# A change to a kernel

A Trainium2 kernel in raw Bass for eight cores. Each change is traced through the code before it is run; then its result is given, and at the end why.

## The inputs

From the reference program:

~~~python
kernel_name = 'mk_seq_preln_d1_jaxref_1024_db268a'
def setup_inputs(seed: int = 0):
    np.random.seed(seed)
    _w = jnp.asarray
    def _L0_attn_setup():
        import jax, jax.numpy as jnp
        import numpy as np
        NUM_HEADS = 1
        LN_EPS = 1e-05
        key = jax.random.key(seed)
        ks = jax.random.split(key, 4)
        B, L, D = (8, 4096, 1024)
        x = jax.random.normal(ks[0], (B, L, D), dtype=jnp.float32)
        qkv_w = jax.random.normal(ks[1], (3 * D, D), dtype=jnp.float32) * np.float32(np.sqrt(1.0 / D))
        qkv_b = jnp.zeros((3 * D,), dtype=jnp.float32)
        proj_w = jax.random.normal(ks[2], (D, D), dtype=jnp.float32) * np.float32(np.sqrt(1.0 / D))
        proj_b = jnp.zeros((D,), dtype=jnp.float32)
        return {'x': x, 'norm_w': jnp.ones((D,), dtype=jnp.float32), 'norm_b': jnp.zeros((D,), dtype=jnp.float32), 'qkv_w': qkv_w, 'qkv_b': qkv_b, 'proj_w': proj_w, 'proj_b': proj_b}
    _L0_attn_in = _L0_attn_setup()
    def _L0_ffn_setup():
        import jax, jax.numpy as jnp
        import numpy as np
        MANT_BITS = 8
        _PWL_X = jnp.linspace(-4.0, 4.0, 33, dtype=jnp.float32)
        _PWL_Y = 0.5 * _PWL_X * (1.0 + jax.lax.erf(_PWL_X / jnp.sqrt(jnp.float32(2.0))))
        def float2fix(x, mantissa_bits):
            s = jnp.float32(2.0 ** mantissa_bits)
            q = jnp.round(x * s) / s
            return x + jax.lax.stop_gradient(q - x)
        def pwlin_gelu_basic(x, mantissa_bits_in, mantissa_bits_out):
            xq = float2fix(x, mantissa_bits_in)
            y = jnp.interp(xq, _PWL_X, _PWL_Y)
            y = jnp.where(xq > 4.0, xq, jnp.where(xq < -4.0, jnp.float32(0.0), y))
            return float2fix(y, mantissa_bits_out)
        key = jax.random.key(seed)
        k_x, k_w1, k_b1, k_w2, k_b2 = jax.random.split(key, 5)
        dim, ff_dim = (1024, 4096)
        B, S = (32, 512)
        sc1 = 1.0 / np.sqrt(dim)
        sc2 = 1.0 / np.sqrt(ff_dim)
        return {'x': jax.random.normal(k_x, (B, S, dim), dtype=jnp.float32), 'w1': jax.random.uniform(k_w1, (dim, ff_dim), jnp.float32, -sc1, sc1), 'b1': jax.random.uniform(k_b1, (ff_dim,), jnp.float32, -sc1, sc1), 'w2': jax.random.uniform(k_w2, (ff_dim, dim), jnp.float32, -sc2, sc2), 'b2': jax.random.uniform(k_b2, (dim,), jnp.float32, -sc2, sc2)}
    _L0_ffn_in = _L0_ffn_setup()
    _d = {
        "L0_attn_x": _L0_attn_in["x"],
        "L0_attn_norm_w": _L0_attn_in["norm_w"],
        "L0_attn_norm_b": _L0_attn_in["norm_b"],
        "L0_attn_qkv_w": _L0_attn_in["qkv_w"],
        "L0_attn_qkv_b": _L0_attn_in["qkv_b"],
        "L0_attn_proj_w": _L0_attn_in["proj_w"],
        "L0_attn_proj_b": _L0_attn_in["proj_b"],
        "L0_ffn_w1": _L0_ffn_in["w1"],
        "L0_ffn_b1": _L0_ffn_in["b1"],
        "L0_ffn_w2": _L0_ffn_in["w2"],
        "L0_ffn_b2": _L0_ffn_in["b2"],
    }
    _x0 = _d["L0_attn_x"]
    _d["L0_attn_x"] = jax.random.normal(jax.random.fold_in(jax.random.key(seed), 1), (16, 2048, 1024), dtype=_x0.dtype)
    del _x0
    return _d
~~~

## The kernel

This version passes the check below. Parts that the changes do not touch are left out, as marked.

~~~python
import contextlib
import numpy as np
import ml_dtypes
import concourse.bass as bass
import concourse.mybir as mybir
from concourse.bass_utils import run_bass_kernel_spmd
F32 = mybir.dt.float32
BF16 = mybir.dt.bfloat16
I32 = mybir.dt.int32
AF = mybir.ActivationFunctionType
ALU = mybir.AluOpType
AX = mybir.AxisListType
T = 4096
TB = 2048
NB = 16
D = 1024
FF = 4096
NF = 32
LAG = 5
N_TOKENS = [[24], [25, 26], [27], [28, 29], [30], [31], [], [], []]
NX = 4
SCALE = float(np.float32(1.0) / np.float32(np.sqrt(np.float32(2048.0))))
EPS = 1e-5
BASE = 1152
CAP = 229344
OFF_Z = BASE
OFF_WQ = OFF_Z + 32768
OFF_WK = OFF_WQ + 16384
OFF_P = OFF_WK + 16384
OFF_GW = OFF_P + 16384
OFF_WV = OFF_GW + 16384
OFF_TM = OFF_WV + 16384
OFF_ZT = OFF_TM + 16384
OFF_N = OFF_ZT + 32768
OFF_EZ = OFF_N + 16384
OFF_RING = OFF_EZ + 4096
OFF_RB = OFF_RING + 6 * 4096
OFF_NW = OFF_RB + 4096
OFF_ROWS = OFF_NW + 4096
OFF_BVR = OFF_ROWS + 4096
OFF_SMALL = OFF_BVR + 2048
DTB = {F32: 4, BF16: 2, I32: 4}
LO = [0, 1, 2, 3]
HI = [4, 5, 6, 7]
XB = [LO, HI]
YB = [HI, LO]
G_GROUPS = [(0, 512, 1024, 0, 0), (1, 640, 1024, 1, 0), (7, 896, 1024, 1, 384), (2, 768, 1024, 2, 0),
            (6, 768, 1024, 2, 256), (3, 896, 1024, 3, 0), (5, 640, 1024, 3, 128), (3, 384, 896, 4, 0),
            (2, 256, 768, 5, 0), (4, 512, 1024, 6, 0), (1, 128, 640, 7, 0), (0, 0, 512, 8, 0)]
G_BANK = [[0, 1, 2, 3, 6, 5, 7, 4, 0], [2, 3, 1, 2, 3, 0, 1, 2, 3]]
G_ORDER = [0, 1, 2, 3, 4, 5, 6, 9, 7, 8, 10, 11]
G_SLOTS = [[0], [1, 2], [3, 4], [5, 6], [7], [8], [9], [10], [11]]
OUT0_SLOTS = {0: [0, 1], 1: [2], 2: [3], 3: [4], 4: [5], 6: [6], 7: [7], 8: [8]}
TR_PLACE = {7: (1, 0), 6: (2, 0), 5: (3, 0), 4: (0, 0), 3: (0, 512), 2: (3, 640), 1: (2, 768)}
RING_UNITS = ([("T", 0, k) for k in range(8)] + [("X", 1, t) for t in range(16)]
# ... lines 56 to 59 left out
UNIT = {unit: u for u, unit in enumerate(RING_UNITS)}
def h_bank(n):
    return 4 + (n % 4 if n < 32 else n % 2)
def build_program():
    nc = bass.Bass("TRN2", target_bir_lowering=False, dynamic_dma_scratch_size=1024)
    def din(name, shape, dtype=F32):
        return nc.dram_tensor(name, shape, dtype, kind="ExternalInput").ap()
    xs = din("xs", [T, D])
    xt_h = din("xt_h", [2, D, TB])
    wq_h = din("wq_h", [4, 128, 2048])
    wk_h = din("wk_h", [4, 128, 2048])
    wv_h = din("wv_h", [4, 128, 2048])
    p_h = din("p_h", [4, 128, 2048])
# ... lines 73 to 83 left out
    ys = nc.dram_tensor("ys", [T, D], F32, kind="ExternalOutput").ap()
    mscr = nc.dram_tensor("mscr", [2, TB], F32, kind="Internal").ap()
    z2scr = nc.dram_tensor("z2scr", [T, D], BF16, kind="Internal").ap()
    x1scr = nc.dram_tensor("x1scr", [T, D], F32, kind="Internal").ap()
    with contextlib.ExitStack() as stack:
        E = stack.enter_context
        def sb(name, shape, dtype, off):
            need = DTB[dtype]
            for s_ in shape[1:]:
                need *= s_
            assert off + need <= CAP, (name, off, need)
            return nc.alloc_sbuf_tensor_at(name, list(shape), dtype, offset=off)
        Z = sb("Z", [128, 16, 1024], BF16, OFF_Z)
        wq = sb("wq", [128, 8, 1024], BF16, OFF_WQ)
# ... lines 98 to 115 left out
        xin = [sb(f"xin{i}", [128, 1024], F32, xin_off[i]) for i in range(16)]
# ... lines 117 to 138 left out
        def small(name, shape, dtype=F32):
            need = DTB[dtype]
            for s_ in shape[1:]:
                need *= s_
            off = small_next[0]
            small_next[0] = off + (need + 31) // 32 * 32
            return sb(name, shape, dtype, off)
# ... lines 146 to 154 left out
        mv = small("mv", [128, 32, 2])
        sd = small("sd", [128, 32])
        sr = small("sr", [128, 32])
        nms = small("nms", [128, 32])
# ... lines 159 to 176 left out
        ceps2 = small("ceps2", [128, 1])
        c025 = small("c025", [128, 1])
        ones = small("ones", [128, 1])
        warm = small("warm", [128, 1])
        pf = E(nc.psum_tensor("pf", [128, 4096], F32))
        def bank(i, n=512, off=0):
            return pf[:, 512 * i + off:512 * i + off + n]
        def bank16(i):
            return pf[:, 512 * i:512 * (i + 1)].bitcast(BF16)
        names = ["d_const", "d_nwb", "d_nbb", "d_rows", "d_pb", "d_b2", "d_ms", "d_w2b", "d_half",
                 "pe_g", "pe_mt", "pe_tr", "pe_t1", "pe_sum", "pe_mv", "pe_s", "pe_m", "pe_n", "pe_rb", "pe_out",
                 "pe_h", "pe_y", "pe_o",
                 "v_set", "v_z", "v_mt", "v_bn", "v_st", "v_sr", "v_nms", "v_ap", "v_a12", "v_g", "v_t1", "v_sc", "v_col", "v_rows",
                 "v_max", "v_mb", "v_bv", "v_bvs", "v_bvr", "v_rc", "v_m", "v_n", "v_rb",
                 "v_x1", "v_bn2", "v_st2", "v_sr2", "v_bits", "v_ar", "v_d", "v_mul", "v_h", "v_u", "v_o",
                 "a_sd", "a_z", "a_sdx", "a_tr", "a_t1", "a_exp", "a_w", "a_m", "a_n", "a_tl", "a_sd2",
                 "a_z2", "a_k", "a_g", "a_i",
                 "g_acc", "g_ms", "g_nms2", "g_zt", "g_rb", "g_d", "g_b2"]
        S = {n: E(nc.semaphore(n)) for n in names}
        d_ring = [E(nc.semaphore(f"d_ring{i}")) for i in range(6)]
        d_x1st = [E(nc.semaphore(f"d_x1st{i}")) for i in range(4)]
        d_z2st = [E(nc.semaphore(f"d_z2st{i}")) for i in range(2)]
        d_z2cm = [E(nc.semaphore(f"d_z2cm{i}")) for i in range(2)]
        d_xh = [E(nc.semaphore(f"d_xh{i}")) for i in range(NX)]
        d_out = [E(nc.semaphore(f"d_out{i}")) for i in range(NX)]
        d_xin = [E(nc.semaphore(f"d_xin{i}")) for i in range(16)]
        d_mrow = [E(nc.semaphore(f"d_mrow{i}")) for i in range(4)]
        d_wq = [E(nc.semaphore(f"d_wq{i}")) for i in range(2)]
        d_wk = [E(nc.semaphore(f"d_wk{i}")) for i in range(2)]
        d_wv = [E(nc.semaphore(f"d_wv{i}")) for i in range(2)]
        d_p = [E(nc.semaphore(f"d_p{i}")) for i in range(2)]
        d_w1 = [E(nc.semaphore(f"d_w1{i}")) for i in range(8)]
        d_w2a = [E(nc.semaphore(f"d_w2a{i}")) for i in range(8)]
        def landed(eng, u):
            eng.wait_ge(d_ring[u % 6], 16 * (u // 6 + 1))
        def sync_program(s):
            def wait_slot(u):
                kind, b, i = RING_UNITS[u - 6]
                if kind == "T":
                    s.wait_ge(S["g_zt"], 16 * b + i + 1)
                elif kind == "X":
                    s.wait_ge(S["a_z"], 16 + i + 1)
                else:
                    s.wait_ge(S["a_tl"], 16 * b + i + 1)
            def load(u):
                if u >= 6:
                    wait_slot(u)
                kind, b, i = RING_UNITS[u]
                if kind == "T":
                    src = xt_h[b][128 * (i % 8):128 * (i % 8 + 1), 1024 * (i // 8):1024 * (i // 8 + 1)]
                else:
                    src = x_tile(16 * b + i)
                s.dma_start(out=ring[u % 6][:], in_=src).then_inc(d_ring[u % 6], 16)
            def store_means(b):
                s.wait_ge(S["v_mt"], b + 1)
                s.dma_start(out=mscr[b].rearrange("(t p) -> t p", p=128), in_=mt[:]).then_inc(S["d_ms"], 16)
            def load_mean_row(b, h):
                s.wait_ge(S["d_ms"], 16 * (b + 1))
                s.dma_start(out=mrow[2 * b + h][:],
                            in_=mscr[b, 1024 * h:1024 * (h + 1)].partition_broadcast(128)
                            ).then_inc(d_mrow[2 * b + h], 16)
            def load_bias_rows():
                s.dma_start(out=bqk[0:2, :], in_=bq2_h).then_inc(S["d_rows"], 16)
                s.dma_start(out=bqk[32:34, :], in_=bk2_h).then_inc(S["d_rows"], 16)
            def load_z2cm(c, js=range(8)):
                for j in js:
                    s.dma_start(out=z2cm[c % 2][:, j, :],
                                in_=z2scr[512 * c:512 * (c + 1), 128 * j:128 * (j + 1)],
                                transpose=True).then_inc(d_z2cm[c % 2], 16)
            def x_tile(g):
                return xs[128 * g:128 * (g + 1), :]
            s.dma_start(out=xin[0][:, 0:512], in_=xs[0:128, 0:512]).then_inc(d_xin[0], 16)
            s.dma_start(out=xin[0][:, 512:1024], in_=xs[0:128, 512:1024]).then_inc(S["d_half"], 16)
            for t in range(1, 16):
                s.dma_start(out=xin[t][:], in_=x_tile(t)).then_inc(d_xin[t], 16)
            s.dma_start(out=nwb[:], in_=nwb_h).then_inc(S["d_nwb"], 16)
            for dst, src in ((ident[:], ident_h), (cols[:], cols_h), (c2[:], c2_h)):
                s.dma_start(out=dst, in_=src).then_inc(S["d_const"], 16)
            s.wait_ge(d_wv[0], 32)
            s.dma_start(out=nbb[:], in_=nbb_h).then_inc(S["d_nbb"], 16)
            load_bias_rows()
            store_means(0)
            s.dma_start(out=rbb[:], in_=pbb_h).then_inc(S["d_pb"], 16)
            load_mean_row(0, 0)
            for u in range(UNIT["X", 1, 6]):
# ... lines 262 to 266 left out
            def store_z2(g):
                s.wait_ge(S["a_z2"], g + 1)
                s.dma_start(out=z2scr[128 * g:128 * (g + 1), :], in_=z2b[g % 2][:]).then_inc(d_z2st[g % 2], 16)
# ... lines 270 to 293 left out
            s.wait_ge(S["v_x1"], 16)
            s.dma_start(out=rbb[:], in_=pbb_h).then_inc(S["d_pb"], 16)
            for u in range(UNIT["T", 1, 6], UNIT["O", 1, 6]):
                load(u)
# ... lines 298 to 304 left out
            s.wait_ge(S["g_rb"], 32)
            s.dma_start(out=b2b[:], in_=b2b_h).then_inc(S["d_b2"], 16)
            s.wait_ge(S["a_tl"], 32)
            for i in range(4):
# ... lines 309 to 311 left out
            def half_tile(ap, c, k):
                r = 128 * (4 * c + k % 4)
                return ap[r:r + 128, 512 * (k // 4):512 * (k // 4 + 1)]
            def load_half(n):
                if n >= NX:
                    s.wait_ge(d_out[n % NX], 16 * (n // NX))
                s.dma_start(out=xh[n % NX][:], in_=half_tile(x1scr, n // 8, n % 8)).then_inc(d_xh[n % NX], 16)
# ... lines 319 to 332 left out
        def tensor_program(t):
            def g_mm(b, idx, tile, start, stop):
                row, c0, c1, gb_, off = G_GROUPS[idx]
                first = off == 0
                return t.matmul(bank(G_BANK[b][gb_], c1 - c0, off), Z[:, tile, 128 * row:128 * (row + 1)],
                                Z[:, tile, c0:c1], start=start, stop=stop, skip_group_check=not first)
            def transposes(b, j):
                if j == 7 or b == 1:
                    t.wait_ge(S["d_const"], 48)
                bk, off = TR_PLACE[j]
                out = bank16(bk)
                for i in range(j):
                    mm = t.transpose(out[:, off + 128 * i:off + 128 * (i + 1)], gm[:, i, 128 * j:128 * (j + 1)],
                                     ident[:])
                mm.then_inc(S["pe_tr"], 1)
            def col_sums(b, bk):
                t.wait_ge(S["g_acc"], 15 * (b + 1))
                for j in range(8):
                    mm = t.matmul(bank(bk, 1, j), acc[:, 128 * j:128 * (j + 1)], ones[:], start=True, stop=True)
                mm.then_inc(S["pe_sum"], 1)
            def mean_rows(b):
                t.wait_ge(S["g_ms"], 5 * (b + 1))
                for i in range(3):
                    mm = t.matmul(pf[0:16, 256:384], mpart[:, i, :], ident[:], start=(i == 0), stop=(i == 2),
                                  skip_group_check=True)
                mm.then_inc(S["pe_mt"], 1)
            def t1_tile(b, i):
                h, d = i // 8, 7 - i % 8 if b == 0 else i % 8
                if b == 0 and h == 0 and d < 7:
                    t.wait_ge(S["a_tr"], 7 - d)
                if i >= 4:
                    q = i - 4
                    t.wait_ge(S["v_t1"] if q % 2 else S["a_t1"], 8 * b + q // 2 + 1)
                for j in range(8):
                    if b == 0 and h == 0 and d == 7:
                        t.wait_ge(d_wq[j // 4], 32)
                    mm = t.matmul(bank(YB[b][3 - i % 4]), gm[:, j, 128 * d:128 * (d + 1)],
                                  wq[:, j, 512 * h:512 * (h + 1)], start=(j == 0), stop=(j == 7))
                mm.then_inc(S["pe_t1"], 1)
            def matvecs(b):
                t.wait_ge(S["v_col"], b + 1)
                o = 512 * XB[b][0]
                for j in range(8):
                    if b == 0 and j % 4 == 0:
                        t.wait_ge(d_wk[j // 4], 32)
                    for h in range(2):
                        t.matmul(pf[32 * h:32 * h + 2, o:o + 512], colq[:, j, :], wq[:, j, 512 * h:512 * (h + 1)],
# ... lines 380 to 401 left out
            def wait_m(b, i):
                t.wait_ge(S["v_m"] if i % 2 else S["a_m"], 8 * b + i // 2 + 1)
# ... lines 404 to 422 left out
            def wait_n_slot(b, s):
                if s in (8, 9):
                    t.wait_ge(S["v_rb"], 2 * b + s - 7)
                else:
                    j = s if s < 8 else s - 2
                    t.wait_ge(S["v_n"] if j % 2 else S["a_n"], 8 * b + j // 2 + 1)
            def n_stage(b):
# ... lines 430 to 432 left out
                for kt in range(8):
                    if b == 0 and kt % 4 == 0:
                        t.wait_ge(d_wv[kt // 4], 32)
                    wait_m(b, 2 * kt)
                    wait_m(b, 2 * kt + 1)
# ... lines 438 to 559 left out
            def w1_col(ft, j):
                o = 512 * (j % 2) + 128 * (ft % 4)
                return slice(o, o + 128)
            HALF1_BANKS = [6, 7]
            def y_tile(c, ft, tt):
                q, r = ft // 8, ft % 8
                return yt[:, r, q, tt, :] if c % 2 == 0 else yt[:, r, tt, q, :]
            def ffn1(c, ft):
                n = 32 * c + ft
                if n >= 34:
                    t.wait_ge(S["a_k"], n - 1)
                elif n >= 4:
                    t.wait_ge(S["a_k"], n - 3)
                if c == 0 and ft % 4 == 0:
                    t.wait_ge(d_w1[ft // 4], 32)
                for j in range(8):
                    mm = t.matmul(bank(h_bank(n)), w1[:, 4 * (ft // 4) + j // 2, w1_col(ft, j)],
                                  z2cm[c % 2][:, j, :], start=(j == 0), stop=(j == 7))
                mm.then_inc(S["pe_h"], 1)
# ... lines 579 to 590 left out
            def second_half(c, tt, r):
# ... lines 592 to 598 left out
                if c == 0 and tt == 0 and r == 0:
                    t.wait_ge(S["d_w2b"], 128)
                if tt == 0:
                    t.wait_ge(S["a_i"], 32 * c + 24 + r + 1)
# ... lines 603 to 639 left out
        def vector_program(v):
# ... lines 641 to 644 left out
            def stats(g):
                if g < 16:
                    v.wait_ge(d_xin[g], 16)
                    src = xin[g]
                else:
                    u = UNIT["X", 1, g - 16]
                    landed(v, u)
                    src = ring[u % 6]
                if g >= 2:
                    v.wait_ge(S["v_st"], g - 1)
                for h in range(2):
                    if g == 0 and h == 1:
                        v.wait_ge(S["d_half"], 16)
                    v.bn_stats(out=bn[g % 2][:, h, :], in_=src[:, 512 * h:512 * (h + 1)]
                               ).then_inc(S["v_bn"], 1)
                v.wait_ge(S["v_bn"], 2 * g + 2)
                v.bn_aggr(out=mv[:, g, :], in_=bn[g % 2][:]).then_inc(S["v_st"], 1)
            def finish_stats(g):
                v.wait_ge(S["a_sd"], g + 1)
                v.reciprocal(out=sr[:, g:g + 1], in_=sd[:, g:g + 1]).then_inc(S["v_sr"], 1)
                v.wait_ge(S["v_sr"], g + 1)
                v.tensor_scalar(out=nms[:, g:g + 1], in0=mv[:, g, 0:1], scalar1=sr[:, g:g + 1], scalar2=-1.0,
                                op0=ALU.mult, op1=ALU.mult).then_inc(S["v_nms"], 1)
            def mean_evict(b):
                v.wait_ge(S["pe_mt"], b + 1)
                if b == 1:
                    v.wait_ge(S["d_ms"], 16)
                v.tensor_copy(out=mt[:], in_=pf[0:16, 256:384]).then_inc(S["v_mt"], 1)
            def residual_scales(b):
                o = slice(16 * b, 16 * (b + 1))
                v.wait_ge(S["a_sdx"], b + 1)
                v.reciprocal(out=sx[:, o], in_=sdx[:, o]).then_inc(S["v_ap"], 1)
                v.wait_ge(S["v_ap"], b + 1)
                v.tensor_scalar(out=A1[:, o], in0=sx[:, o], scalar1=1.0, scalar2=None, op0=ALU.add)
                v.scalar_tensor_tensor(out=A2[:, o], in0=mv[:, o, 0], scalar=-1.0, in1=sx[:, o],
                                       op0=ALU.mult, op1=ALU.mult).then_inc(S["v_a12"], 1)
            def gram_evict(b, idx):
                row, c0, c1, gb_, off = G_GROUPS[idx]
                v.scalar_tensor_tensor(out=gm[:, row, c0:c1], in0=bank(G_BANK[b][gb_], c1 - c0, off),
                                       scalar=nwc[:, row:row + 1], in1=nwb[:, c0:c1],
                                       op0=ALU.mult, op1=ALU.mult).then_inc(S["v_g"], 1)
            def t1_evict(b, i):
                h, d = i // 8, 7 - i % 8 if b == 0 else i % 8
                if b == 1 and h == 0:
                    v.wait_ge(d_x1st[d // 2], 64)
                    v.wait_ge(S["a_z2"], 12 + d // 2 + 1)
                v.wait_ge(S["pe_t1"], 16 * b + i + 1)
                v.tensor_copy(out=t1m[:, d, 512 * h:512 * (h + 1)],
                              in_=bank(YB[b][3 - i % 4])).then_inc(S["v_t1"], 1)
            def columns(b, bk):
                v.wait_ge(S["pe_sum"], b + 1)
                if b == 0:
                    v.wait_ge(S["d_const"], 48)
                    for cc, k in ((colq, 1), (colk, 0)):
                        v.tensor_copy(out=cc[:, :, k], in_=nbc)
                else:
                    v.wait_ge(S["pe_mv"], 1)
                v.tensor_tensor(out=sc[:], in0=bank(bk, 8), in1=nwc, op=ALU.mult).then_inc(S["v_sc"], 1)
                v.wait_ge(S["v_sc"], b + 1)
                v.tensor_copy(out=colk[:, :, 1], in_=sc[:])
                v.scalar_tensor_tensor(out=colq[:, :, 0], in0=nbc, scalar=2048.0, in1=sc[:],
                                       op0=ALU.mult, op1=ALU.add).then_inc(S["v_col"], 1)
            def query_row(b, h, p):
                o = 512 * XB[b][0]
                v.scalar_tensor_tensor(out=rq[p:p + 2, 512 * h:512 * (h + 1)], in0=bqk[0:2, 512 * h:512 * (h + 1)],
                                       scalar=c2[:], in1=pf[32 * h:32 * h + 2, o:o + 512], op0=ALU.mult,
                                       op1=ALU.add).then_inc(S["v_rows"], 1)
            def key_row(b, h):
                o, p = 512 * XB[b][0], 64 + 32 * h
                v.tensor_tensor(out=rk[32 * h:32 * h + 2, 512 * h:512 * (h + 1)], in0=pf[p:p + 2, o:o + 512],
                                in1=bqk[32:34, 512 * h:512 * (h + 1)], op=ALU.add).then_inc(S["v_rows"], 1)
            def first_rows(b):
                v.wait_ge(S["d_rows"], 32 * (b + 1))
                if b == 1:
                    v.wait_ge(S["pe_s"], 8)
                    v.wait_ge(S["g_zt"], 16)
                v.wait_ge(S["pe_mv"], b + 1)
                query_row(b, 0, 0)
                query_row(b, 0, 32)
                key_row(b, 0)
                key_row(b, 1)
            def last_rows(b):
                query_row(b, 1, 0)
                query_row(b, 1, 32)
            def softmax_tile(b, qt, between):
                n = 8 * b + qt
                pair = YB[b][2 * (qt % 2)]
                v.wait_ge(S["pe_s"], n + 1)
                v.reduce_max(out=mx[:, n:n + 1], in_=pf[:, 512 * pair:512 * pair + 1024],
                             axis=AX.X).then_inc(S["v_max"], 1)
                v.wait_ge(S["v_max"], n + 1)
                v.tensor_scalar(out=mxb[:, n:n + 1], in0=mx[:, n:n + 1], scalar1=-SCALE, scalar2=None,
                                op0=ALU.mult).then_inc(S["v_mb"], 1)
                between()
                v.wait_ge(S["a_exp"], n + 1)
                v.reciprocal(out=rc[:, n:n + 1], in_=su[:, n:n + 1]).then_inc(S["v_rc"], 1)
            def bias_v(j):
                v.wait_ge(d_wv[j // 4], 32)
                if j == 0:
                    v.wait_ge(S["d_nbb"], 16)
                else:
                    v.wait_ge(S["v_bv"], j)
                v.scalar_tensor_tensor(out=junk[:], in0=wv[:, j, :], scalar=1.0, in1=nbb[:], op0=ALU.mult,
                                       op1=ALU.mult, accum_out=bvn[:, j:j + 1]).then_inc(S["v_bv"], 1)
            def bias_v_rows():
                v.wait_ge(S["v_bv"], 8)
                v.tensor_tensor(out=bvs[:], in0=bvn[:], in1=bvc, op=ALU.add).then_inc(S["v_bvs"], 1)
                v.wait_ge(S["v_bvs"], 1)
                for j in range(8):
                    v.tensor_scalar(out=bvr[:, j, :], in0=ident[:], scalar1=0.0, scalar2=bvs[:, j:j + 1],
                                    op0=ALU.mult, op1=ALU.add).then_inc(S["v_bvr"], 1)
            def m_evict(b, i):
                v.wait_ge(S["pe_m"], 16 * b + i + 1)
                v.tensor_copy(out=mm_[:, i // 2, 512 * (i % 2):512 * (i % 2 + 1)],
                              in_=bank((XB[b] + YB[b])[i % 8])).then_inc(S["v_m"], 1)
            def n_evict(b, i):
                s = i if i < 8 else i + 2
                v.wait_ge(S["pe_n"], 16 * b + i + 1)
                if i == 1:
                    v.wait_ge(S["g_zt"], 8 if b == 0 else 32)
                v.tensor_scalar(out=nn[:, i // 2, 512 * (i % 2):512 * (i % 2 + 1)],
                                in0=bank((XB[b] + YB[b])[s % 8]), scalar1=nwc[:, i // 2:i // 2 + 1],
                                scalar2=None, op0=ALU.mult).then_inc(S["v_n"], 1)
            def rb_evict(b):
                v.wait_ge(S["d_pb"], 16 * (b + 1))
                for h in range(2):
                    v.wait_ge(S["pe_rb"], 2 * b + h + 1)
                    v.tensor_tensor(out=rbb[:, 512 * h:512 * (h + 1)], in0=bank(XB[b][h]),
                                    in1=rbb[:, 512 * h:512 * (h + 1)], op=ALU.add).then_inc(S["v_rb"], 1)
            def x1_tile(b, m):
                g = 16 * b + m
                pair = YB[b][2 * (m % 2)]
                v.wait_ge(S["pe_out"], g + 1)
                v.wait_ge(S["g_rb"], g + 1)
                v.scalar_tensor_tensor(out=xo[g % 4][:], in0=pf[:, 512 * pair:512 * pair + 1024],
                                       scalar=sr[:, g:g + 1], in1=xo[g % 4][:], op0=ALU.mult,
                                       op1=ALU.add).then_inc(S["v_x1"], 1)
            def x1_scale(g):
                v.wait_ge(S["a_sd2"], g + 1)
                v.reciprocal(out=sr2[:, g:g + 1], in_=sd2[:, g:g + 1]).then_inc(S["v_sr2"], 1)
            def x1_stats(g):
                v.wait_ge(S["v_x1"], g + 1)
                if g >= 2:
                    v.wait_ge(S["v_st2"], g - 1)
                else:
                    v.wait_ge(S["v_st"], 32)
                for h in range(2):
                    v.bn_stats(out=bn[g % 2][:, h, :], in_=xo[g % 4][:, 512 * h:512 * (h + 1)]
                               ).then_inc(S["v_bn2"], 1)
                v.wait_ge(S["v_bn2"], 2 * g + 2)
                v.bn_aggr(out=mv2[:, g, :], in_=bn[g % 2][:]).then_inc(S["v_st2"], 1)
# ... lines 796 to 811 left out
            finish_stats(0)
            v.wait_ge(S["v_nms"], 1)
            v.tensor_scalar(out=Z[:, 0, 512:1024], in0=xin[0][:, 512:1024], scalar1=sr[:, 0:1], scalar2=nms[:, 0:1],
                            op0=ALU.mult, op1=ALU.add).then_inc(S["v_z"], 1)
            stats(1)
            finish_stats(1)
            for g in range(2, 17):
                if g < 16:
                    stats(g)
                if g >= 3:
                    finish_stats(g - 1)
            v.wait_ge(S["d_nwb"], 16)
            v.wait_ge(S["d_const"], 48)
            for k, idx in enumerate(G_ORDER):
                v.wait_ge(S["pe_g"], [1, 3, 3, 5, 5, 7, 7, 11, 11, 11, 11, 12][k])
                gram_evict(0, idx)
            for i in range(1, 12, 2):
                t1_evict(0, i)
                if i == 5:
                    bias_v(0)
                elif i == 7:
                    mean_evict(0)
                    bias_v(1)
                    bias_v(2)
                elif i == 9:
                    bias_v(3)
            columns(0, XB[0][3])
            bias_v(4)
            t1_evict(0, 13)
            bias_v(5)
            bias_v(6)
            residual_scales(0)
            t1_evict(0, 15)
            first_rows(0)
            for qt in range(8):
                softmax_tile(0, qt, lambda: last_rows(0) if qt == 0 else bias_v(7) if qt == 1 else None)
            bias_v_rows()
            for i in range(8):
                m_evict(0, 2 * i + 1)
                stats(16 + i)
                if i >= 1:
                    finish_stats(15 + i)
# ... lines 854 to 874 left out
            for i in range(9):
# ... lines 876 to 879 left out
                else:
                    n_evict(1, 2 * i - 1)
            v.tensor_scalar(out=b1x[:], in0=b1c, scalar1=256.0, scalar2=None, op0=ALU.mult).then_inc(S["v_set"], 1)
            out_stage(1)
            def low_bits(n):
                v.wait_ge(S["a_k"], n + 1)
                if n >= 5:
                    v.wait_ge(S["a_i"], n - 4)
                elif n == 4:
                    v.wait_ge(S["a_tl"], 32)
                elif n >= 2:
                    v.wait_ge(d_z2st[n - 2], 256)
                v.tensor_scalar(out=rbits[n % 5][:], in0=kb[n % 3][:], scalar1=63, scalar2=None,
                                op0=ALU.bitwise_and).then_inc(S["v_bits"], 1)
            def high_bits(n):
                v.wait_ge(S["v_bits"], n + 1)
                v.tensor_scalar(out=kb[n % 3][:], in0=kb[n % 3][:], scalar1=-64, scalar2=None,
                                op0=ALU.bitwise_and).then_inc(S["v_ar"], 1)
            def difference(n):
                v.wait_ge(S["a_g"], n + 1)
                v.tensor_tensor(out=gb[n % 3][:], in0=gb[n % 3][:], in1=ga[n % 3][:],
                                op=ALU.subtract).then_inc(S["v_d"], 1)
            def weigh(n):
                if n < 32:
                    v.wait_ge(S["v_d"], n + 1)
                else:
                    v.wait_ge(S["g_d"], n - 31)
                v.scalar_tensor_tensor(out=gb[n % 3][:], in0=rbits[n % 5][:], scalar=4.0, in1=gb[n % 3][:],
                                       op0=ALU.mult, op1=ALU.mult).then_inc(S["v_mul"], 1)
            def interpolate(n):
                v.wait_ge(S["v_mul"], n + 1)
                v.scalar_tensor_tensor(out=rbits[n % 5][:], in0=ga[n % 3][:], scalar=256.0, in1=gb[n % 3][:],
                                       op0=ALU.mult, op1=ALU.add).then_inc(S["v_h"], 1)
            def out_half(n):
                c, h, tt = n // 8, (n % 8) // 4, n % 4
# ... lines 915 to 929 left out
                v.scalar_tensor_tensor(out=xh[n % NX][:], in0=ub[:], scalar=float(2.0 ** -8),
                                       in1=xh[n % NX][:], op0=ALU.mult, op1=ALU.add).then_inc(S["v_o"], 1)
            out_steps = {4: 0, 5: 1, 7: 2, 8: 3, 10: 4, 16: 5, 24: 6}
            for n in range(259):
# ... lines 934 to 951 left out
            for n in range(56, 64):
                out_half(n)
        def scalar_program(a):
            a.wait_ge(S["v_set"], 1)
            a.activation(out=warm[:], in_=ceps[:], func=AF.Sqrt)
            def std(g):
                a.wait_ge(S["v_st"], g + 1)
                a.activation(out=sd[:, g:g + 1], in_=mv[:, g, 1:2], func=AF.Sqrt, bias=ceps2[:],
                             scale=float(1.0 + EPS)).then_inc(S["a_sd"], 1)
            def normalise(g):
                a.wait_ge(S["v_nms"], g + 1)
                if g < 16:
                    a.wait_ge(d_xin[g], 16)
                    src = xin[g]
                else:
                    u = UNIT["X", 1, g - 16]
                    landed(a, u)
                    src = ring[u % 6]
                if g == 16:
                    a.wait_ge(S["pe_g"], 12)
                    a.wait_ge(S["g_acc"], 15)
                cs = slice(0, 512 if g == 0 else 1024)
                a.activation(out=Z[:, g % 16, cs], in_=src[:, cs], func=AF.Identity, bias=nms[:, g:g + 1],
                             scale=sr[:, g:g + 1]).then_inc(S["a_z"], 1)
            def std_residual(b):
                o = slice(16 * b, 16 * (b + 1))
                a.wait_ge(S["v_st"], 16 * (b + 1))
                a.activation(out=sdx[:, o], in_=mv[:, o, 1], func=AF.Sqrt, bias=ceps[:],
                             scale=1.0).then_inc(S["a_sdx"], 1)
            def mirror(b, j):
                bk, off = TR_PLACE[j]
                a.wait_ge(S["pe_tr"], 7 * b + 8 - j)
                a.activation(out=gm[:, j, 0:128 * j], in_=bank16(bk)[:, off:off + 128 * j], func=AF.Copy,
                             scale=1.0).then_inc(S["a_tr"], 1)
            def t1_evict(b, i):
                h, d = i // 8, 7 - i % 8 if b == 0 else i % 8
                if b == 1 and h == 0:
                    a.wait_ge(d_x1st[d // 2], 64)
                    a.wait_ge(S["a_z2"], 12 + d // 2 + 1)
                a.wait_ge(S["pe_t1"], 16 * b + i + 1)
                a.activation(out=t1m[:, d, 512 * h:512 * (h + 1)], in_=bank(YB[b][3 - i % 4]), func=AF.Copy,
                             scale=1.0).then_inc(S["a_t1"], 1)
            def weights(b, qt):
                n = 8 * b + qt
                a.wait_ge(S["v_rc"], n + 1)
                a.activation(out=wsm[:, qt, :], in_=eb[n % 2][:], func=AF.Copy,
                             scale=rc[:, n:n + 1]).then_inc(S["a_w"], 1)
# ... lines 999 to 1016 left out
            def m_evict(b, i):
                a.wait_ge(S["pe_m"], 16 * b + i + 1)
                a.activation(out=mm_[:, i // 2, 512 * (i % 2):512 * (i % 2 + 1)],
                             in_=bank((XB[b] + YB[b])[i % 8]), func=AF.Copy, scale=1.0).then_inc(S["a_m"], 1)
            def n_evict(b, i):
                s = i if i < 8 else i + 2
                a.wait_ge(S["pe_n"], 16 * b + i + 1)
                if i == 0:
                    a.wait_ge(S["v_bv"], 8)
                    a.wait_ge(S["g_zt"], 8 if b == 0 else 32)
                    a.wait_ge(S["v_rows"], 6 * (b + 1))
                a.activation(out=nn[:, i // 2, 512 * (i % 2):512 * (i % 2 + 1)],
                             in_=bank((XB[b] + YB[b])[s % 8]), func=AF.Copy,
                             scale=nwc[:, i // 2:i // 2 + 1]).then_inc(S["a_n"], 1)
# ... lines 1031 to 1043 left out
            def std2(g):
                a.wait_ge(S["v_st2"], g + 1)
                a.activation(out=sd2[:, g:g + 1], in_=mv2[:, g, 1:2], func=AF.Sqrt, bias=ceps[:],
                             scale=1.0).then_inc(S["a_sd2"], 1)
            def normalise2(b, g):
                m = g - 16 * b
                a.wait_ge(S["g_nms2"], g + 1)
                if m == 0:
                    a.wait_ge(S["pe_sum"], 2)
                    a.wait_ge(S["a_w"], 8 * (b + 1))
                if m >= 2:
                    a.wait_ge(d_z2st[g % 2], 128 * b + 16 * (m // 2))
                a.activation(out=z2b[g % 2][:], in_=xo[g % 4][:], func=AF.Identity, bias=nms2[:, g:g + 1],
                             scale=sr2[:, g:g + 1]).then_inc(S["a_z2"], 1)
            def hidden(n):
                if n == 0:
                    a.wait_ge(S["v_set"], 2)
                a.wait_ge(S["pe_h"], n + 1)
                if n >= 3:
                    a.wait_ge(S["a_g"], n - 2)
                a.activation(out=kb[n % 3][:], in_=bank(h_bank(n)), func=AF.Identity,
                             bias=b1x[:, n % 32:n % 32 + 1], scale=256.0).then_inc(S["a_k"], 1)
            def gelus(n):
                a.wait_ge(S["v_ar"], n + 1)
                if n >= 3:
                    a.wait_ge(S["v_h"], n - 2)
                elif n == 2:
                    a.wait_ge(S["a_tl"], 32)
                a.activation(out=ga[n % 3][:], in_=kb[n % 3][:], func=AF.Gelu, scale=float(2.0 ** -8))
                a.activation(out=gb[n % 3][:], in_=kb[n % 3][:], func=AF.Gelu, bias=c025[:],
                             scale=float(2.0 ** -8)).then_inc(S["a_g"], 1)
            def activations(n):
                c, q, r = n // 32, n % 32 // 8, n % 8
                a.wait_ge(S["v_h"], n + 1)
                if c >= 1:
                    a.wait_ge(S["pe_y"], n - 31)
                a.activation(out=yt[:, r, q, :, :] if c % 2 == 0 else yt[:, r, :, q, :],
                             in_=rbits[n % 5][:].rearrange("p (a b) -> p a b", a=4), func=AF.Copy,
                             scale=1.0).then_inc(S["a_i"], 1)
# ... lines 1083 to 1097 left out
                        hidden(0)
                    std2(16 * b + m)
            std(0)
            normalise(0)
            std(1)
            normalise(1)
            for g in range(2, 17):
                if g < 16:
                    std(g)
                if g >= 3:
                    normalise(g - 1)
            std_residual(0)
            for j in range(7, 0, -1):
                mirror(0, j)
                if j % 2:
                    t1_evict(0, 7 - j)
            for i in range(8, 16, 2):
# ... lines 1115 to 1150 left out
        def gpsimd_program(g_):
            def accumulate(b, ks):
                if b == 1:
                    g_.wait_ge(S["a_w"], 8)
                else:
                    g_.wait_ge(S["v_z"], 1)
                for k in ks:
                    t0 = k + 1
                    g_.wait_ge(S["a_z"], 16 * b + t0 + 1)
                    if k >= 1:
                        g_.wait_ge(S["g_acc"], 15 * b + k)
                    g_.tensor_tensor(out=acc[:], in0=Z[:, 0, :] if k == 0 else acc[:], in1=Z[:, t0, :],
                                     op=ALU.add).then_inc(S["g_acc"], 1)
            def split_means(b):
                m = mv[:, 16 * b:16 * (b + 1), 0]
                g_.wait_ge(S["v_st"], 16 * (b + 1))
                if b == 1:
                    g_.wait_ge(S["pe_mt"], 1)
                g_.tensor_copy(out=mpart[:, 0, :], in_=m).then_inc(S["g_ms"], 1)
                g_.wait_ge(S["g_ms"], 5 * b + 1)
                g_.tensor_tensor(out=mrest[0][:], in0=m, in1=mpart[:, 0, :], op=ALU.subtract).then_inc(S["g_ms"], 1)
                g_.wait_ge(S["g_ms"], 5 * b + 2)
                g_.tensor_copy(out=mpart[:, 1, :], in_=mrest[0][:]).then_inc(S["g_ms"], 1)
                g_.wait_ge(S["g_ms"], 5 * b + 3)
                g_.tensor_tensor(out=mrest[1][:], in0=mrest[0][:], in1=mpart[:, 1, :],
                                 op=ALU.subtract).then_inc(S["g_ms"], 1)
                g_.wait_ge(S["g_ms"], 5 * b + 4)
                g_.tensor_copy(out=mpart[:, 2, :], in_=mrest[1][:]).then_inc(S["g_ms"], 1)
            def centre(b, k):
                u = UNIT["T", b, k]
                h, j = k // 8, k % 8
                if j == 0:
                    g_.wait_ge(d_mrow[2 * b + h], 16)
                    if b == 1:
                        g_.wait_ge(S["pe_out"], 8 * (h + 1))
                landed(g_, u)
                g_.tensor_tensor(out=zt[:, j, 1024 * h:1024 * (h + 1)], in0=ring[u % 6][:], in1=mrow[2 * b + h][:],
                                 op=ALU.subtract).then_inc(S["g_zt"], 1)
            def pair(w, i):
                return w[:, 2 * i:2 * i + 2, :].rearrange("p a b -> p (a b)")
            def load_wq(i):
                g_.dma_start(out=pair(wq, i), in_=wq_h[i]).then_inc(d_wq[i // 2], 16)
            def load_wk(i):
                g_.dma_start(out=pair(wk, i), in_=wk_h[i]).then_inc(d_wk[i // 2], 16)
            def load_wv(i):
                g_.dma_start(out=pair(wv, i), in_=wv_h[i]).then_inc(d_wv[i // 2], 16)
            def load_p(i):
                g_.dma_start(out=pair(pw, i), in_=p_h[i]).then_inc(d_p[i // 2], 16)
            def load_w1(i):
                g_.dma_start(out=pair(w1, i), in_=w1_h[i]).then_inc(d_w1[i // 2], 16)
            def load_w2a(k):
                g_.dma_start(out=w2[0][:, 4 * k:4 * k + 4, :].rearrange("p a b -> p (a b)"),
                             in_=w2_h[0, k]).then_inc(d_w2a[k], 16)
            def load_w2b(k):
                g_.dma_start(out=w2[1][:, 4 * k:4 * k + 4, :].rearrange("p a b -> p (a b)"),
                             in_=w2_h[1, k]).then_inc(S["d_w2b"], 16)
            def add_row(b, m):
                g = 16 * b + m
                g_.wait_ge(S["a_tl"], g + 1)
                g_.tensor_tensor(out=xo[g % 4][:], in0=xo[g % 4][:], in1=rbb[:], op=ALU.add).then_inc(S["g_rb"], 1)
            def scale_tile(g):
                g_.wait_ge(S["v_sr2"], g + 1)
                g_.tensor_scalar(out=nms2[:, g:g + 1], in0=mv2[:, g, 0:1], scalar1=sr2[:, g:g + 1],
                                 scalar2=-1.0, op0=ALU.mult, op1=ALU.mult).then_inc(S["g_nms2"], 1)
            accumulate(0, range(7))
            for i in range(4):
                load_wq(i)
            for k in range(7, 11):
                accumulate(0, [k])
                load_wv(k - 7)
            for k in range(11, 15):
                accumulate(0, [k])
                load_wk(k - 11)
            split_means(0)
            for i in range(4):
                load_p(i)
            for k in range(8):
                centre(0, k)
            accumulate(1, range(15))
# ... lines 1230 to 1267 left out
            for k in range(8):
                load_w2b(k)
            g_.wait_ge(S["d_b2"], 16)
            g_.tensor_scalar(out=b2b[:], in0=b2b[:], scalar1=256.0, scalar2=None,
                             op0=ALU.mult).then_inc(S["g_b2"], 1)
            for n in range(32, 256):
                g_.wait_ge(S["a_g"], n + 1)
# ... lines 1275 to 1283 left out
_CACHE = {}
def kernel(L0_attn_x, L0_attn_norm_w, L0_attn_norm_b, L0_attn_qkv_w, L0_attn_qkv_b,
           L0_attn_proj_w, L0_attn_proj_b, L0_ffn_w1, L0_ffn_b1, L0_ffn_w2, L0_ffn_b2):
    def f32(a):
        return np.ascontiguousarray(np.asarray(a, dtype=np.float32))
    x = f32(L0_attn_x)
    qkv_w, qkv_b = f32(L0_attn_qkv_w), f32(L0_attn_qkv_b)
# ... lines 1291 to 1293 left out
    def bcast(row):
        return np.ascontiguousarray(np.broadcast_to(row[None, :], (128, D)))
    def col(vec):
        return vec.reshape(-1, 128).T
    def pairs(slices):
        return f32(slices.reshape(-1, 2, 128, D).transpose(0, 2, 1, 3)).reshape(-1, 128, 2 * D)
    com = dict(
        wq_h=pairs(qkv_w[0:D].T), wk_h=pairs(qkv_w[D:2 * D].T), wv_h=pairs(qkv_w[2 * D:3 * D]), p_h=pairs(p.T),
        w1_h=pairs(w1.reshape(4, 2, 128, 8, 512).transpose(3, 0, 2, 1, 4)),
        w2_h=f32(w2.reshape(8, 4, 128, 2, 512).transpose(3, 0, 2, 1, 4)).reshape(2, 8, 128, 2048),
        nwb_h=bcast(nw), nbb_h=bcast(nb), pbb_h=bcast(pb), b2b_h=bcast(b2),
        bq2_h=f32(np.stack([qkv_b[0:D], qkv_b[0:D]])),
        bk2_h=f32(np.stack([qkv_b[D:2 * D], np.zeros(D, np.float32)])),
        c2_h=np.array([[2048.0], [1.0]], dtype=np.float32),
# ... lines 1308 to 1325 left out
~~~

## The check

Each version is built for the chip and then run in the instruction-level simulator with its race detector on. The run must end, and the outputs must be finite and agree with the reference within bounds. A version can fail by a data race, a semaphore race, a deadlock, NaN or inf, wrong values, a read of memory that it has not written, or a refusal by the build. The simulator fills memory that was never written with NaN and refuses most reads of bytes that still belong to an earlier tile. The race detector takes semaphore waits and drains, with what follows from them, as order. Queue order serves between TensorE's matmuls and transposes, except in the row-tile case below; on another engine it does not order a compute instruction's write after an earlier compute instruction's read, whatever the distance. It also counts as data races, when nothing orders them, two engines on one PSUM bank and 32-partition quadrant, reads included; two matmuls from different row tiles of one tiling mode into one bank and quadrant; and two Pool instructions in which different Q7 cores both read or both write the same 16 partitions, the cores being counted from each operand's start partition. A wait on an engine's compute instruction covers its earlier compute instructions. Most reads of SBUF or PSUM bytes last written under another tensor's name are refused, padding included.

## Change 1, to the kernel above

~~~diff
--- before.py
+++ after.py
@@ -19,6 +19,8 @@
 LAG = 5
 N_TOKENS = [[24], [25, 26], [27], [28, 29], [30], [31], [], [], []]
 NX = 4
+TOKEN_GROUPS = [[0], [1]] + [[g, g + 1] for g in range(2, 14, 2)] + [[g] for g in range(14, 32)]
+GROUP_OF = {g: k + 1 for k, tiles in enumerate(TOKEN_GROUPS) for g in tiles}
 SCALE = float(np.float32(1.0) / np.float32(np.sqrt(np.float32(2048.0))))
 EPS = 1e-5
 BASE = 1152
@@ -201,7 +203,7 @@
         d_out = [E(nc.semaphore(f"d_out{i}")) for i in range(NX)]
         d_xin = [E(nc.semaphore(f"d_xin{i}")) for i in range(16)]
         d_mrow = [E(nc.semaphore(f"d_mrow{i}")) for i in range(4)]
-        d_wq = [E(nc.semaphore(f"d_wq{i}")) for i in range(2)]
+        d_wq = [E(nc.semaphore(f"d_wq{i}")) for i in range(4)]
         d_wk = [E(nc.semaphore(f"d_wk{i}")) for i in range(2)]
         d_wv = [E(nc.semaphore(f"d_wv{i}")) for i in range(2)]
         d_p = [E(nc.semaphore(f"d_p{i}")) for i in range(2)]
@@ -247,7 +249,9 @@
                 return xs[128 * g:128 * (g + 1), :]
             s.dma_start(out=xin[0][:, 0:512], in_=xs[0:128, 0:512]).then_inc(d_xin[0], 16)
             s.dma_start(out=xin[0][:, 512:1024], in_=xs[0:128, 512:1024]).then_inc(S["d_half"], 16)
-            for t in range(1, 16):
+            s.dma_start(out=xin[1][:, 0:512], in_=xs[128:256, 0:512]).then_inc(d_xin[1], 16)
+            s.dma_start(out=xin[1][:, 512:1024], in_=xs[128:256, 512:1024]).then_inc(S["d_half"], 16)
+            for t in range(2, 16):
                 s.dma_start(out=xin[t][:], in_=x_tile(t)).then_inc(d_xin[t], 16)
             s.dma_start(out=nwb[:], in_=nwb_h).then_inc(S["d_nwb"], 16)
             for dst, src in ((ident[:], ident_h), (cols[:], cols_h), (c2[:], c2_h)):
@@ -364,8 +368,8 @@
                     q = i - 4
                     t.wait_ge(S["v_t1"] if q % 2 else S["a_t1"], 8 * b + q // 2 + 1)
                 for j in range(8):
-                    if b == 0 and h == 0 and d == 7:
-                        t.wait_ge(d_wq[j // 4], 32)
+                    if b == 0 and i % 8 == 0 and j % 4 == 0:
+                        t.wait_ge(d_wq[2 * h + j // 4], 16)
                     mm = t.matmul(bank(YB[b][3 - i % 4]), gm[:, j, 128 * d:128 * (d + 1)],
                                   wq[:, j, 512 * h:512 * (h + 1)], start=(j == 0), stop=(j == 7))
                 mm.then_inc(S["pe_t1"], 1)
@@ -653,18 +657,19 @@
                 if g >= 2:
                     v.wait_ge(S["v_st"], g - 1)
                 for h in range(2):
-                    if g == 0 and h == 1:
-                        v.wait_ge(S["d_half"], 16)
+                    if g <= 1 and h == 1:
+                        v.wait_ge(S["d_half"], 16 * (g + 1))
                     v.bn_stats(out=bn[g % 2][:, h, :], in_=src[:, 512 * h:512 * (h + 1)]
                                ).then_inc(S["v_bn"], 1)
                 v.wait_ge(S["v_bn"], 2 * g + 2)
                 v.bn_aggr(out=mv[:, g, :], in_=bn[g % 2][:]).then_inc(S["v_st"], 1)
             def finish_stats(g):
-                v.wait_ge(S["a_sd"], g + 1)
-                v.reciprocal(out=sr[:, g:g + 1], in_=sd[:, g:g + 1]).then_inc(S["v_sr"], 1)
-                v.wait_ge(S["v_sr"], g + 1)
-                v.tensor_scalar(out=nms[:, g:g + 1], in0=mv[:, g, 0:1], scalar1=sr[:, g:g + 1], scalar2=-1.0,
-                                op0=ALU.mult, op1=ALU.mult).then_inc(S["v_nms"], 1)
+                k, n = GROUP_OF[g], len(TOKEN_GROUPS[GROUP_OF[g] - 1])
+                v.wait_ge(S["a_sd"], k)
+                v.reciprocal(out=sr[:, g:g + n], in_=sd[:, g:g + n]).then_inc(S["v_sr"], 1)
+                v.wait_ge(S["v_sr"], k)
+                v.scalar_tensor_tensor(out=nms[:, g:g + n], in0=mv[:, g:g + n, 0], scalar=-1.0, in1=sr[:, g:g + n],
+                                       op0=ALU.mult, op1=ALU.mult).then_inc(S["v_nms"], 1)
             def mean_evict(b):
                 v.wait_ge(S["pe_mt"], b + 1)
                 if b == 1:
@@ -815,11 +820,14 @@
                             op0=ALU.mult, op1=ALU.add).then_inc(S["v_z"], 1)
             stats(1)
             finish_stats(1)
-            for g in range(2, 17):
-                if g < 16:
-                    stats(g)
-                if g >= 3:
-                    finish_stats(g - 1)
+            stats(2)
+            for g in range(3, 15, 2):
+                stats(g)
+                stats(g + 1)
+                finish_stats(g - 1)
+            stats(15)
+            finish_stats(14)
+            finish_stats(15)
             v.wait_ge(S["d_nwb"], 16)
             v.wait_ge(S["d_const"], 48)
             for k, idx in enumerate(G_ORDER):
@@ -827,24 +835,21 @@
                 gram_evict(0, idx)
             for i in range(1, 12, 2):
                 t1_evict(0, i)
-                if i == 5:
-                    bias_v(0)
-                elif i == 7:
+                if i == 7:
                     mean_evict(0)
-                    bias_v(1)
-                    bias_v(2)
-                elif i == 9:
-                    bias_v(3)
             columns(0, XB[0][3])
-            bias_v(4)
             t1_evict(0, 13)
-            bias_v(5)
-            bias_v(6)
             residual_scales(0)
             t1_evict(0, 15)
             first_rows(0)
+            def beside_scores(qt):
+                if qt == 0:
+                    last_rows(0)
+                else:
+                    bias_v(qt - 1)
             for qt in range(8):
-                softmax_tile(0, qt, lambda: last_rows(0) if qt == 0 else bias_v(7) if qt == 1 else None)
+                softmax_tile(0, qt, lambda: beside_scores(qt))
+            bias_v(7)
             bias_v_rows()
             for i in range(8):
                 m_evict(0, 2 * i + 1)
@@ -955,13 +960,16 @@
             a.wait_ge(S["v_set"], 1)
             a.activation(out=warm[:], in_=ceps[:], func=AF.Sqrt)
             def std(g):
-                a.wait_ge(S["v_st"], g + 1)
-                a.activation(out=sd[:, g:g + 1], in_=mv[:, g, 1:2], func=AF.Sqrt, bias=ceps2[:],
+                n = len(TOKEN_GROUPS[GROUP_OF[g] - 1])
+                a.wait_ge(S["v_st"], g + n)
+                a.activation(out=sd[:, g:g + n], in_=mv[:, g:g + n, 1], func=AF.Sqrt, bias=ceps2[:],
                              scale=float(1.0 + EPS)).then_inc(S["a_sd"], 1)
             def normalise(g):
-                a.wait_ge(S["v_nms"], g + 1)
+                a.wait_ge(S["v_nms"], GROUP_OF[g])
                 if g < 16:
                     a.wait_ge(d_xin[g], 16)
+                    if g == 1:
+                        a.wait_ge(S["d_half"], 32)
                     src = xin[g]
                 else:
                     u = UNIT["X", 1, g - 16]
@@ -1101,11 +1109,14 @@
             normalise(0)
             std(1)
             normalise(1)
-            for g in range(2, 17):
-                if g < 16:
-                    std(g)
-                if g >= 3:
-                    normalise(g - 1)
+            for g in range(2, 14, 2):
+                std(g)
+                normalise(g)
+                normalise(g + 1)
+            std(14)
+            std(15)
+            normalise(14)
+            normalise(15)
             std_residual(0)
             for j in range(7, 0, -1):
                 mirror(0, j)
@@ -1189,7 +1200,9 @@
             def pair(w, i):
                 return w[:, 2 * i:2 * i + 2, :].rearrange("p a b -> p (a b)")
             def load_wq(i):
-                g_.dma_start(out=pair(wq, i), in_=wq_h[i]).then_inc(d_wq[i // 2], 16)
+                h, j = i // 2, 4 * (i % 2)
+                g_.dma_start(out=wq[:, j:j + 4, 512 * h:512 * (h + 1)],
+                             in_=wq_h[i].rearrange("p (a b) -> p a b", a=4)).then_inc(d_wq[i], 16)
             def load_wk(i):
                 g_.dma_start(out=pair(wk, i), in_=wk_h[i]).then_inc(d_wk[i // 2], 16)
             def load_wv(i):
@@ -1217,10 +1230,10 @@
                 load_wq(i)
             for k in range(7, 11):
                 accumulate(0, [k])
-                load_wv(k - 7)
+                load_wk(k - 7)
             for k in range(11, 15):
                 accumulate(0, [k])
-                load_wk(k - 11)
+                load_wv(k - 11)
             split_means(0)
             for i in range(4):
                 load_p(i)
@@ -1298,7 +1311,8 @@
     def pairs(slices):
         return f32(slices.reshape(-1, 2, 128, D).transpose(0, 2, 1, 3)).reshape(-1, 128, 2 * D)
     com = dict(
-        wq_h=pairs(qkv_w[0:D].T), wk_h=pairs(qkv_w[D:2 * D].T), wv_h=pairs(qkv_w[2 * D:3 * D]), p_h=pairs(p.T),
+        wq_h=f32(qkv_w[0:D].T.reshape(2, 4, 128, 2, 512).transpose(3, 0, 2, 1, 4)).reshape(4, 128, 2048),
+        wk_h=pairs(qkv_w[D:2 * D].T), wv_h=pairs(qkv_w[2 * D:3 * D]), p_h=pairs(p.T),
         w1_h=pairs(w1.reshape(4, 2, 128, 8, 512).transpose(3, 0, 2, 1, 4)),
         w2_h=f32(w2.reshape(8, 4, 128, 2, 512).transpose(3, 0, 2, 1, 4)).reshape(2, 8, 128, 2048),
         nwb_h=bcast(nw), nbb_h=bcast(nb), pbb_h=bcast(pb), b2b_h=bcast(b2),
~~~

### Trace

1. Hunks in order.
- `TOKEN_GROUPS`, `GROUP_OF`: new index tables over the 32 token tiles.
- `d_wq`: two semaphores become four.
- Sync: `xin[1]` arrives in two halves, on `d_xin[1]` and `d_half`. Tiles 2 to 15 are as before.
- `t1_tile`: waits on `d_wq[2 * h + j // 4]` at 16.
- `stats`: the `d_half` wait now covers g = 0 and g = 1, with value `16 * (g + 1)`.
- `finish_stats` and `std`: operate on groups; counts in `a_sd`, `v_sr`, `v_nms` change; `nms` now comes from `scalar_tensor_tensor`.
- Vector loop: statistics in pairs; `bias_v` moves beside the softmax tiles.
- `normalise`: `v_nms` by group, and `d_half` at 32 for g = 1.
- Scalar loop: pairs.
- `load_wq`, `wq_h`: blocks of four row slices by one column half.
- Pool: `load_wk` now precedes `load_wv`.

2. Group tables. The groups are [0], [1], then [2,3], [4,5], ..., [12,13] (six), then [14] to [31] (eighteen), 26 in all. `GROUP_OF[0]`=1, `[1]`=2, `[2]`=`[3]`=3, `[12]`=`[13]`=8, `[14]`=9, `[15]`=10, `[16]`=11, `[31]`=26. The later `finish_stats(15 + i)` calls run single groups, so their counts continue from 11.

3. Does the paired pipeline deadlock? Vector runs stats 2, then for g=3 stats 3, stats 4, `finish_stats(2)`; for g=7 stats 7, 8, finish 6; for g=13 stats 13, 14, finish 12; then stats 15, finish 14, finish 15. Scalar's `std(2)` waits `v_st` >= 4, which stats 3 supplies, and makes `a_sd` 3. Vector's `finish_stats(2)` waits 3 and makes `v_nms` 3, which releases `normalise(2)` and `normalise(3)`. At the end, `std(14)` waits 15, `std(15)` waits 16, giving `a_sd` 9 and 10, matching groups 9 and 10. No cycle arises here.

4. Is `mv` ordered before the grouped read? `finish_stats(2)` reads `mv[:, 2:4, 0]` after `a_sd` >= 3; that increment followed `v_st` >= 4, so both `bn_aggr` results are complete. `sr[:, 2:4]` is read after `v_sr` >= 3, which counts its own reciprocal. Both SBUF inputs start at partition 0, one quadrant, and (-1 * mean) * sr equals the former value. `bn[g % 2]` reuse is still held by `v_st` >= g - 1. These close.

5. Wq layout. `qkv_w[0:D].T` reshaped to (2, 4, 128, 2, 512) and transposed by (3, 0, 2, 1, 4) gives (h, jh, p, jj, 512), so i = 2h + jh. `load_wq(i)` uses h = i // 2 and j = 4 * (i % 2), the same order: i=0 fills rows 0-3 of half 0, i=1 rows 4-7 of half 0, i=3 rows 4-7 of half 1. Each semaphore belongs to one DMA, so a wait of 16 is a full count. `t1_tile(0, 0)` waits `d_wq[0]` at j=0 and `d_wq[1]` at j=4; `t1_tile(0, 8)` waits `d_wq[2]` and `d_wq[3]`. `matvecs` is partly left out, but it waits `v_col`, and `columns` follows `t1_evict(0, 11)`, which waits `pe_t1` >= 12, so all four parts have been waited for.

6. Moved `bias_v`. Softmax tiles qt=1 to 7 call `bias_v(0)` to `bias_v(6)`, then `bias_v(7)`, then `bias_v_rows` waits `v_bv` >= 8. Chain waits j = 1..7 hold. `bias_v(0)` still waits `d_nbb` and `d_wv[0]`. Scalar's `n_evict(0, 0)` waits `v_bv` 8, which comes earlier in Vector's program than any `n_evict`. The addresses of `junk` and `nbb` are in left-out lines, so aliasing from the longer life cannot be settled.

7. Swapped Pool loads. `load_wk(0)` is now issued after `accumulate(0, [7])`, that is, after `a_z` >= 9, where it used to follow `a_z` >= 13. If some `xin` tile from 12 to 15 lay inside `wk`, that would overwrite unread input. One 4096-byte load per normalised tile makes the question a real one, but `xin_off` is left out; the point stays open and carries no verdict by itself. The sync wait on `d_wv[0]` now passes later, and nothing in Pool's printed path to it depends on the loads behind it.

8. `d_half`. The sync program issues in a row, with no wait among them:
`s.dma_start(out=xin[0][:, 512:1024], ...).then_inc(S["d_half"], 16)`,
`s.dma_start(out=xin[1][:, 0:512], ...).then_inc(d_xin[1], 16)`,
`s.dma_start(out=xin[1][:, 512:1024], ...).then_inc(S["d_half"], 16)`.
The first consumer is `stats(0)` at h=1: `v.wait_ge(S["d_half"], 16)`, followed by `bn_stats` over `xin[0][:, 512:1024]`. The total that can arrive is 32, from two DMAs in flight together. Does 16 prove that the first of them landed?

9. The Trainium skill's DMA page says that a DMA's 16 is made of single increments from the engines it uses, and that two DMAs in flight on one semaphore let a wait for the first pass on the second's early completions. It also says that DMAs issued on one queue do not complete in issue order. With 128 partitions, k=16: eight increments of the tile-0 half and eight of the tile-1 half already make 16. Does anything hold back the second DMA until the wait has been met? No sync wait occurs before `s.wait_ge(d_wv[0], 32)`, long after all the `xin` loads. So the value 16 can be met by different increments, and `bn_stats` could then read part of `xin[0]` that has not landed.

10. Does another wait cover it? `stats(0)` also waits `d_xin[0]` >= 16, but that counts only columns 0 to 511. The later waits are sound: `stats(1)` and `normalise(1)` wait `d_half` >= 32, the full sum. Vector's `Z[:, 0, 512:1024]` write reads the same half and relies on the same wait at 16.

11. How do the other shared semaphores compare? `d_const` has three DMAs and is waited for at 48; `d_rows` has two per call of `load_bias_rows` and is first waited for at 32; `d_w2b` has eight, at 128; `d_wv[i]` has two, at 32. Ring reuse goes through `wait_slot` before the next load. In those visible cases either the full count is taken or the next DMA is held back. Before the change `d_half` had one DMA, so its 16 was exact. The partial wait is new.

12. Weighing. Steps 3 to 5 close; steps 6 and 7 leave aliasing questions on unseen lines, with step 7 a possible data race at tile 12. Step 9 is fixed by printed lines, holds on every schedule as an ambiguous wait, and is met at the very first tile. The forecast is a semaphore race on `d_half`, with a data race as the nearest alternative.

Verdict before the run: it fails with a semaphore race (chance of passing: 9 in 100).

### Result

The version failed with a semaphore race.

~~~text
SemaphoreRace: DVE (I-8013) waits for semaphore $108 d_half >= 16, which can be met by SP (I-163) (incremented it to 16) and also by SP (I-165) (incremented it to 32): on hardware the wait may pass after either.
~~~

## Trying a fix

Step 9 found it: I-163 and I-165 are the second-half loads of `xin[0]` and `xin[1]`, and I-8013 is `stats(0)` waiting for 16 on `d_half`. A semaphore of its own for the `xin[1]` half makes both counts exact and keeps the split load.

~~~diff
--- before.py
+++ after.py
@@ -186,5 +186,5 @@
         def bank16(i):
             return pf[:, 512 * i:512 * (i + 1)].bitcast(BF16)
-        names = ["d_const", "d_nwb", "d_nbb", "d_rows", "d_pb", "d_b2", "d_ms", "d_w2b", "d_half",
+        names = ["d_const", "d_nwb", "d_nbb", "d_rows", "d_pb", "d_b2", "d_ms", "d_w2b", "d_half", "d_half1",
                  "pe_g", "pe_mt", "pe_tr", "pe_t1", "pe_sum", "pe_mv", "pe_s", "pe_m", "pe_n", "pe_rb", "pe_out",
                  "pe_h", "pe_y", "pe_o",
@@ -251,5 +251,5 @@
             s.dma_start(out=xin[0][:, 512:1024], in_=xs[0:128, 512:1024]).then_inc(S["d_half"], 16)
             s.dma_start(out=xin[1][:, 0:512], in_=xs[128:256, 0:512]).then_inc(d_xin[1], 16)
-            s.dma_start(out=xin[1][:, 512:1024], in_=xs[128:256, 512:1024]).then_inc(S["d_half"], 16)
+            s.dma_start(out=xin[1][:, 512:1024], in_=xs[128:256, 512:1024]).then_inc(S["d_half1"], 16)
             for t in range(2, 16):
                 s.dma_start(out=xin[t][:], in_=x_tile(t)).then_inc(d_xin[t], 16)
@@ -659,5 +659,5 @@
                 for h in range(2):
                     if g <= 1 and h == 1:
-                        v.wait_ge(S["d_half"], 16 * (g + 1))
+                        v.wait_ge(S["d_half1" if g else "d_half"], 16)
                     v.bn_stats(out=bn[g % 2][:, h, :], in_=src[:, 512 * h:512 * (h + 1)]
                                ).then_inc(S["v_bn"], 1)
@@ -970,5 +970,5 @@
                     a.wait_ge(d_xin[g], 16)
                     if g == 1:
-                        a.wait_ge(S["d_half"], 32)
+                        a.wait_ge(S["d_half1"], 16)
                     src = xin[g]
                 else:
~~~

`d_half` and `d_half1` each count one DMA, so every wait at 16 is a full count, and both readers of the `xin[1]` half wait for it. The printed lists hold 148 semaphores; with `d_half` as number 108 and ninth in the list, the last would likely be 247, below 256. The remaining risk is a hidden data race from the earlier `load_wk` or the later `bias_v` over memory placed in left-out lines. Chance of passing: 82 in 100.

The patched version passed the check.

The run confirms that one semaphore for each right half removes the reported race, and no second fault shows in the simulator; the patched version was not run on a chip. The patch cures the fault without adding order or giving up any part of the change; it costs one semaphore. No other printed place shows the same slip. The run does not show where the left-out lines place `junk`, `nbb` and the `xin` tiles.

## Why change 1 failed

A wait for a count below the total proves a DMA's landing only if every increment that it does not count is ordered after the wait, or after the increments that it counts. Here the increments of the `xin[1]` half are ordered after neither. The Trainium skill's DMA page gives the reason: each engine adds its increment when its own share has landed, and issue order on a queue is not completion order. In the passing kernel `d_half` had a single DMA, so its 16 was exact. A chip would be at risk too: the same page reports stale reads on trn2 from two in-flight DMAs sharing a semaphore. This kernel on a chip: not run.

The trace in hindsight. The forecast was right. Step 9 decided it, by asking whether 16 on `d_half` proves that the first DMA landed; steps 8 and 10 removed the other protections.

Steps 6 and 7 left aliasing open because `xin_off` and the placement of `junk` and `nbb` are not printed. The patched version keeps both the swapped loads and the moved `bias_v`, and leaves the sync wait on `d_wv[0]` as it was; the simulator finds no race in them.

To carry over. When a load is split or a second DMA is pointed at an existing semaphore, check every wait below the new total: unless the later DMA's increments are ordered after that wait, or after the increments that the wait counts, a partial count does not show which DMA landed. DMAs that can be in flight together and are waited for separately need a semaphore each.
